# A change to a kernel

A Trainium2 kernel in raw Bass. Each change is traced through the code before it is run; then its result is given, and at the end why.

## The inputs

The reference program's inputs, by name, type and shape:

~~~text
x: float32 [8, 128, 256]
ctx_2048: float32 [8, 128, 256]
mask_Bx1x2048_fk1: float32 [8, 1, 256]
L0_attn_Wq: float32 [256, 2048]
L0_attn_Wk: float32 [256, 2048]
L0_attn_Wv: float32 [256, 4096]
L0_attn_Wo: float32 [4096, 256]
L0_attn_Wa: float32 [256, 16]
L0_attn_Wb: float32 [256, 16]
L0_attn_qcw: float32 [2048, 4]
L0_attn_qcb: float32 [2048]
L0_attn_kcw: float32 [2048, 4]
L0_attn_kcb: float32 [2048]
L0_attn_vcw: float32 [4096, 4]
L0_attn_vcb: float32 [4096]
L0_xattn_Wq: float32 [128, 128]
L0_xattn_bq: float32 [128]
L0_xattn_Wk: float32 [128, 128]
L0_xattn_bk: float32 [128]
L0_xattn_Wv: float32 [128, 128]
L0_xattn_bv: float32 [128]
L0_ffn_router_w: float32 [8, 256]
L0_ffn_shared_gate: float32 [176, 256]
L0_ffn_shared_up: float32 [176, 256]
L0_ffn_shared_down: float32 [256, 176]
L0_ffn_w_gate: float32 [8, 176, 256]
L0_ffn_w_up: float32 [8, 176, 256]
L0_ffn_w_down: float32 [8, 256, 176]
~~~

## The kernel

This version passes the check below. Parts that the changes do not touch are left out, as marked.

~~~python
from contextlib import ExitStack
import numpy as np
import concourse.bass as bass
from concourse import mybir
F32, F16, BF16 = mybir.dt.float32, mybir.dt.float16, mybir.dt.bfloat16
ACT = mybir.ActivationFunctionType
ALU = mybir.AluOpType
AX = mybir.AxisListType
P = 128
B, T, H = 8, 128, 256
CH = H // P
HK, DK, VE = 16, 128, 256
TAPS = 4
TILES = 2 + VE // P
G = 2
NB = B // G
TOK = NB * T
STEPS = HK * G
LOOPS = STEPS // 4 - 2
LEVELS = 7
XH, XD = 16, 8
NE, NI, NIH = 8, 176, 88
# ... lines 23 to 26 left out
UNITS = B * 8
LAG = 6
# ... lines 29 to 67 left out
def need(eng, sem, value):
    if isinstance(value, int) and value <= 0:
        return
    eng.wait_ge(sem, value)
# ... lines 72 to 79 left out
def build(nc, d, out):
    with ExitStack() as whole:
        def sem(name):
            return whole.enter_context(nc.semaphore(name))
        def sb(name, shape, dt, ctx=whole):
            return ctx.enter_context(nc.sbuf_tensor(name, shape, dt))
        psum = whole.enter_context(nc.psum_tensor("psum", [P, 8, 512], F32))
        bank = [psum[:, n, :] for n in range(4)]
        quad = psum[:, 4:8, :]
# ... lines 89 to 93 left out
        mv = sb("mv", [P, B, 2], F32)
        lnv = sb("lnv", [P, B], F32)
        rstd = sb("rstd", [P, B], F32)
        epsc = sb("epsc", [P, 1], F32)
        stackcol = sb("stackcol", [P, 4], F32)
        maskrow = sb("maskrow", [P, B, H], F32)
        maskcol = sb("maskcol", [P, B, 2], F32)
        wqs = sb("wqs", [P, 4, P], F32)
        wks = sb("wks", [P, 4, P], F32)
        wvt = sb("wvt", [P, P], F32)
        bvrow = sb("bvrow", [P, P], F32)
        bias5 = sb("bias5", [5, 2, 4, P], F16)
        mask5 = sb("mask5", [5, B, H], F16)
        kst = sb("kst", [P, B, 4, H], F16)
        vv = sb("vv", [P, B, 2, P], F32)
# ... lines 109 to 146 left out
        decay = lb("decay", [P, NB, 2, T], F32)
        lm = lb("lm", [P, 4, NB, 2, T], F32)
        ct = lb("ct", [P, 4, LEVELS, NB, T], F16)
        ux = lb("ux", [P, 2, NB, 2, T], F16)
        t1b = lb("t1b", [P, NB, T], F16)
        t1c = lb("t1c", [P, NB, T], F16)
        x0h = lb("x0h", [P, NB, T], F16)
        x0f = lb("x0f", [P, NB, T], F32)
        r16 = lb("r16", [P, NB, T], F16)
# ... lines 156 to 166 stand in the diff
            return sb(name, shape, dt, late)
        wgb = fb("wgb", [P, CH, NE, NI], BF16)
        wub = fb("wub", [P, CH, NE, NI], BF16)
        wdb = fb("wdb", [NIH, NE, 2, H], BF16)
        xm = fb("xm", [P, B, H], F32)
        qh = fb("qh", [P, 2, 2 * H], F16)
        qst = fb("qst", [P, 4, 2, H], F16)
        mx = fb("mx", [P, 2, 2, 4, 2], F32)
        mxs = fb("mxs", [P, 2, 2, 4, 2], F32)
        mrow = fb("mrow", [P, 2, 2, 2, 4, 32], F16)
        et = fb("et", [P, 4, 4, 2, H], F32)
        vz = fb("vz", [P, 2, 2, 4, 160], F32)
        oz = fb("oz", [P, 160], F32)
        lden = fb("lden", [P, H], F32)
# ... lines 181 to 186 stand in the diff
        sut = fb("sut", [P, CH, NI], F32)
        sdt = fb("sdt", [NIH, 2, H], F32)
        rwt = fb("rwt", [P, CH, NE], F32)
        iota8 = fb("iota8", [P, NE], F32)
        logit = fb("logit", [P, B, NE], F32)
        expl = fb("expl", [P, B, NE], F32)
        nmax = fb("nmax", [P, B], F32)
        esum = fb("esum", [P, B], F32)
        ersum = fb("ersum", [P, B], F32)
        top = fb("top", [P, B, 8], F32)
        topi = fb("topi", [P, B, 8], mybir.dt.uint32)
        topf = fb("topf", [P, B, 8], F32)
        hot = fb("hot", [P, 2, B, NE], F32)
# ... lines 200 to 208 left out
        x_loaded, consts_loaded, xattn_loaded, experts_loaded, ffn_loaded, stored = [sem(n) for n in names]
        consts_cast, eps_set, tables_loaded = sem("consts_cast"), sem("eps_set"), sem("tables_loaded")
        stats_done, aggr_done, lnvar_done, rstd_done, xn_done = [sem(n) for n in ("stats_done", "aggr_done", "lnvar_done", "rstd_done", "xn_done")]
        xt_psum, xt_high, xt_low, xt_full = [sem(n) for n in ("xt_psum", "xt_high", "xt_low", "xt_full")]
        gate_psum, gate_step, gate_act, cum_psum, gates_done = [sem(n) for n in ("gate_psum", "gate_step", "gate_act", "cum_psum", "gates_done")]
        conv_scaled, conv_set = sem("conv_scaled"), sem("conv_set")
        w_loaded, w_split, w_high = sem("w_loaded"), sem("w_split"), sem("w_high")
        wo_loaded = [sem("wo_loaded0"), sem("wo_loaded1")]
        proj, biased, tapped, silu = [sem(n) for n in ("proj", "biased", "tapped", "silu")]
        squared, norm_psum, norm_sb, norm_ln, rc_done, part_step, rows_psum, rows_sb = [sem(n) for n in (
            "squared", "norm_psum", "norm_sb", "norm_ln", "rc_done", "part_step", "rows_psum", "rows_sb")]
        exponent, decayed, kq_psum, lm_done, masked = [sem(n) for n in ("exponent", "decayed", "kq_psum", "lm_done", "masked")]
        t1b_psum, t1b_sb, uxb_psum, uxb_sb = [sem(n) for n in ("t1b_psum", "t1b_sb", "uxb_psum", "uxb_sb")]
        t1c_psum, t1c_sb, uxc_psum, uxc_sb = [sem(n) for n in ("t1c_psum", "t1c_sb", "uxc_psum", "uxc_sb")]
        x0_full, res_psum, res_sb, y0_psum, y0_sb, y_psum, y_sb, out_psum, added = [sem(n) for n in (
# ... lines 224 to 235 stand in the diff
             "eg_sig", "eg_h", "sd_psum", "de_psum", "acc_step")]
        ubank = [bank[0], bank[1]]
        ebank = [bank[2], bank[3]]
        bt, bx, ctk, cx = [quad[:, n, :] for n in range(4)]
        ybank = [cx, bt]
        rowsp = ebank[0].bitcast(BF16)[:, 0:P]
        normp = ebank[1][:, 0:2 * NB]
        pairs = [psum[:, 2 * n:2 * n + 2, :] for n in range(3)]
        avb, misc = psum[:, 6, :], psum[:, 7, :]
        order = []
        for n in range(UNITS + LAG):
            if n < UNITS:
# ... lines 248 to 258 left out
        def _(sp):
# ... lines 260 to 264 left out
            sp.dma_start(wab[:, :, 0:HK], d["L0_attn_Wa"].rearrange("(c p) n -> p c n", p=P)).then_inc(consts_loaded, 16)
            sp.dma_start(wab[:, :, HK:], d["L0_attn_Wb"].rearrange("(c p) n -> p c n", p=P)).then_inc(consts_loaded, 16)
            sp.dma_start(cw[:], d["conv_w"]).then_inc(consts_loaded, 16)
            sp.dma_start(cb[:], d["conv_b"]).then_inc(consts_loaded, 16)
            def load_w(h):
                hs_ = bass.ds(h * DK, DK)
                sp.dma_start(wraw[:, 0], d["L0_attn_Wk"].rearrange("(c p) n -> p c n", p=P)[:, :, hs_]).then_inc(w_loaded, 16)
                sp.dma_start(wraw[:, 1], d["L0_attn_Wq"].rearrange("(c p) n -> p c n", p=P)[:, :, hs_]).then_inc(w_loaded, 16)
                for v in range(2):
                    sp.dma_start(wraw[:, 2 + v], d["L0_attn_Wv"].rearrange("(c p) n -> p c n", p=P)[:, :, bass.ds(h * VE + v * P, P)]).then_inc(w_loaded, 16)
            def load_wo(h, ring):
                sp.dma_start(wo[:, ring], d["L0_attn_Wo"].rearrange("(v p) n -> p v n", p=P)[:, bass.ds(h * 2, 2), :]).then_inc(wo_loaded[ring], 16)
            def slot(k):
                a = k.at(2)
                if k.c % 2 == 0:
                    if k.i is None and k.c == -2:
# ... lines 281 to 283 left out
                    if nxt.valid():
                        need(sp, w_split, nxt.head)
                        load_w(nxt.head)
                        if nxt.c // 2 >= 2:
# ... lines 288 to 293 stand in the diff
            for dst, name in ((sgt, "shared_gate_t"), (sut, "shared_up_t"), (rwt, "router_t")):
                sp.dma_start(dst[:], d[name].rearrange("(c p) n -> p c n", p=P)).then_inc(ffn_loaded, 16)
            sp.dma_start(sdt[:], d["shared_down_t"].rearrange("(c p) n -> p c n", p=NIH)).then_inc(ffn_loaded, 16)
            sp.dma_start(iota8[:], d["iota8"]).then_inc(ffn_loaded, 16)
            for b in range(B):
                sp.wait_ge(result, b + 1)
                sp.dma_start(out_v[:, b, :], x1[:, b, :]).then_inc(stored, 16)
            sp.wait_ge(stored, 16 * B)
        @block.gpsimd
        def _(pool):
# ... lines 304 to 310 left out
            g.memset(epsc[:], EPS).then_inc(eps_set, 1)
            pool.wait_ge(consts_loaded, 16 * 7)
            g.tensor_copy(ident16[:], ident[:]).then_inc(consts_cast, 1)
# ... lines 314 to 321 stand in the diff
                if user is not None:
                    pool.wait_ge(proj, user.count(4, 8))
# ... lines 324 to 327 left out
                g.tensor_tensor(w, w, c64[:].to_broadcast([P, TILES * CH * P]), ALU.mult).then_inc(w_high, 1)
                pool.wait_ge(w_high, h * 2 + 1)
                g.tensor_tensor(wh, w, zero[:].to_broadcast([P, TILES * CH * P]), ALU.add).then_inc(w_high, 1)
                g.tensor_copy(cwh[:, ring, :, 0:TAPS], cw[:, h]).then_inc(conv_set, 1)
                g.tensor_copy(cwh[:, ring, :, TAPS], cb[:, h]).then_inc(conv_set, 1)
                pool.wait_ge(w_high, h * 2 + 2)
# ... lines 334 to 342 stand in the diff
                    if not st.valid():
                        return
                    pool.wait_ge(lm_done, st.count(2, 2))
                    need(pool, t1c_psum, st.at(-4).count(6, 6))
# ... lines 347 to 353 stand in the diff
                    g.tensor_tensor(parts[:, 0:12], rc[:], zero[:].to_broadcast([P, 12]), ALU.add).then_inc(part_step, 1)
                    pool.wait_ge(part_step, b0.count(4, 1))
                    g.tensor_tensor(rest[:], rc[:], parts[:, 0:12], ALU.subtract).then_inc(part_step, 1)
                    pool.wait_ge(part_step, b0.count(4, 2))
                    g.tensor_tensor(parts[:, 12:24], rest[:], zero[:].to_broadcast([P, 12]), ALU.add).then_inc(part_step, 1)
                    pool.wait_ge(part_step, b0.count(4, 3))
                    g.tensor_tensor(parts[:, 24:36], rest[:], parts[:, 12:24], ALU.subtract).then_inc(part_step, 1)
                if k.c % 2 == 0 and k.at(4).valid():
                    nxt = k.at(4)
# ... lines 363 to 368 stand in the diff
            pool.wait_ge(y_psum, STEPS * 2)
            pool.wait_ge(z_sb, STEPS * 2)
            pool.wait_ge(uxc_psum, STEPS * 6)
            pool.wait_ge(lm_done, STEPS * 2)
            pool.wait_ge(rows_psum, STEPS)
            pool.wait_ge(exponent, STEPS * 2)
# ... lines 375 to 388 stand in the diff
            def widen(b):
                pool.wait_ge(v_ready, 2 * b + 2)
                need(pool, o_psum, 4 * (b - 1))
                for st in range(2):
                    g.tensor_copy(vz[:, b % 2, st].rearrange("p r (g c) -> p r g c", c=40)[:, :, :, 0:XD],
                                  vv[:, b, st].rearrange("p (r g c) -> p r g c", r=4, c=XD)).then_inc(v_wide, 1)
            def split_max(h):
# ... lines 396 to 398 left out
                mr = mrow[:, h % 2].rearrange("p a g r n -> p (g r) a n")
                g.tensor_scalar(ms, m, -1.0 / WSCALE, None, ALU.mult).then_inc(max_scaled, 1)
# ... lines 401 to 403 left out
                g.tensor_tensor(mr[:, :, :, 25], ms, mr[:, :, :, 24], ALU.subtract).then_inc(max_split, 1)
            def weigh(b):
# ... lines 406 to 418 stand in the diff
                if h % 2 == 0:
                    if h // 2 + 2 < B:
# ... lines 421 to 423 left out
                    if h // 2 + 1 < B:
                        widen(h // 2 + 1)
# ... lines 426 to 442 stand in the diff
                act.wait_ge(xt_full, b + 1)
                s.activation(xth[:, :, b * T:(b + 1) * T], xt[:, :, b * T:(b + 1) * T], ACT.Copy).then_inc(xt_high, 1)
# ... lines 445 to 447 left out
            s.activation(ga[:], ga[:], ACT.Exp, scale=-1.0).then_inc(gate_act, 1)
            act.wait_ge(gate_act, 2)
            s.activation(ga[:], ga[:], ACT.Ln, bias=1.0).then_inc(gate_act, 1)
            def t1_copy(psum_sem, sb_sem, dst, src, st, upto):
                act.wait_ge(psum_sem, st.count(6, upto))
                s.activation(dst, src, ACT.Copy).then_inc(sb_sem, 1)
            def slot(k):
# ... lines 455 to 466 left out
                def bias(n):
                    if a.valid():
# ... lines 469 to 472 left out
                        s.activation(y[:, n], ubank[n % 2].rearrange("p (j t) -> p j t", j=NB), ACT.Identity,
                                     scale=cwh[:, (a.c // 2) % 2, n, TAPS - 1:TAPS],
                                     bias=cwh[:, (a.c // 2) % 2, n, TAPS:TAPS + 1]).then_inc(biased, 1)
# ... lines 476 to 490 left out
                def ycopy(hf):
                    if c.valid():
                        act.wait_ge(y_psum, c.count(2, hf + 1))
                        s.activation(pt[:, 2 * hf:2 * hf + 2], ybank[hf][:, 0:256].rearrange("p (j t) -> p j t", j=2), ACT.Copy).then_inc(y_sb, 1)
                def logs():
                    if b0.valid():
                        act.wait_ge(norm_sb, b0.count(1, 1))
                        s.activation(lnn[:], n2m[:], ACT.Ln).then_inc(norm_ln, 1)
                def rowcopy():
                    if b0.valid():
                        act.wait_ge(rows_psum, b0.count(1, 1))
                        s.activation(rows[:], rowsp, ACT.Copy).then_inc(rows_sb, 1)
                def kq_silu():
# ... lines 504 to 508 left out
                    s.activation(kq[:, r].rearrange("p j a t -> p a j t"), y[:, 0:2], ACT.Silu).then_inc(silu, 1)
                    act.wait_ge(silu, a.count(2, 1))
                    need(act, norm_psum, a.count(1, 0))
                    s.activation(sq[:], kq[:, r], ACT.Square).then_inc(squared, 1)
                def v_silu():
                    if not a.valid():
                        return
                    act.wait_ge(tapped, a.count(12, 12))
# ... lines 517 to 534 stand in the diff
                ccopy(5, 0)
                bcopy(2, 0)
                rowcopy()
                bias(1)
# ... lines 539 to 544 left out
                bias(2)
# ... lines 546 to 554 left out
                bias(3)
                k_split(3)
                ycopy(1)
# ... lines 558 to 564 stand in the diff
                s.activation(qh[:, h % 2], misc, ACT.Copy).then_inc(q_high, 1)
            def weights(n):
                gq, rp = n // 2, n % 2
                act.wait_ge(e_psum, n + 1)
                need(act, o_psum, gq - 3)
                s.activation(et[:, gq % 4, 2 * rp:2 * rp + 2].rearrange("p r a t -> p (r a t)"), pair_of("exp", n).rearrange("p r n -> p (r n)"),
                             ACT.Exp, scale=XD ** -0.5).then_inc(e_done, 1)
            def inverse(b):
# ... lines 573 to 594 stand in the diff
                s.activation(ft[:, :, cols], bank[b % 2][:, 0:H].rearrange("p (c t) -> p c t", c=CH), ACT.Copy).then_inc(ft_sb, 1)
                act.wait_ge(ft_sb, b + 1)
                s.activation(ftb[:, :, cols], ft[:, :, cols], ACT.Copy).then_inc(ftb_sb, 1)
            act.wait_ge(lg_max, 2)
            s.activation(expl[:], logit[:], ACT.Exp).then_inc(lg_exp, 1)
            for gr in range(G):
                for ih in range(2):
# ... lines 602 to 604 left out
                    s.activation(sigf[:, ih], quad[0:NIH, 0, :], ACT.Sigmoid).then_inc(sh_sig, 1)
                for n_ in range(NE * 2):
                    n = gr * NE * 2 + n_
# ... lines 608 to 633 stand in the diff
                v.tensor_tensor(xtl[:, :, cols], xt[:, :, cols], xth[:, :, cols], ALU.subtract).then_inc(xt_low, 1)
            dve.wait_ge(gate_psum, 1)
            v.tensor_copy(gz[:], bank[2][:, 0:B * 2 * HK]).then_inc(gate_step, 1)
# ... lines 637 to 640 left out
            v.tensor_copy(gcum[:].rearrange("p h b -> p b h"), bank[3][:, 0:B * HK].rearrange("p (b h) -> p b h", b=B)).then_inc(gates_done, 1)
            dve.wait_ge(gates_done, 1)
# ... lines 643 to 649 stand in the diff
                v.tensor_copy(biash, biasf).then_inc(bias_cast, 1)
                dve.wait_ge(mask_cast, 2)
                m5 = mask5[0:4].rearrange("p b n -> p (b n)")
                v.scalar_tensor_tensor(out=m5, in0=m5, scalar=stackcol[0:4, 3:4], in1=maskrow[0:4].rearrange("p b n -> p (b n)"), op0=ALU.mult, op1=ALU.add).then_inc(mask_ready, 1)
                dve.wait_ge(bias_cast, 1)
                v.tensor_copy(bias5[:], biash).then_inc(bias_cast, 1)
                dve.wait_ge(bias_cast, 2)
                v.scalar_tensor_tensor(out=bias5[0:4].rearrange("p k g n -> p (k g n)"), in0=biash[0:4].rearrange("p k g n -> p (k g n)"),
                                       scalar=stackcol[0:4, 2:3], in1=biasf[0:4].rearrange("p k g n -> p (k g n)"), op0=ALU.mult, op1=ALU.add).then_inc(bias_ready, 1)
            def slot(k):
# ... lines 660 to 707 left out
                def lmul(hf):
                    if b0.valid():
# ... lines 710 to 714 left out
                        v.tensor_tensor(lm[:, b0.c % 4, js].rearrange("p j a t -> p (j a t)"), ebank[hf], decay[:, js].rearrange("p j a t -> p (j a t)"), ALU.mult).then_inc(lm_done, 1)
                def add_out(hf):
                    if c.valid():
                        dve.wait_ge(out_psum, c.count(2, hf + 1))
                        bs = slice(4 * c.group + 2 * hf, 4 * c.group + 2 * hf + 2)
                        need(dve, added, c.at(-1).count(2, hf + 1))
                        v.tensor_tensor(x1[:, bs], x1[:, bs], ctk.rearrange("p (j n) -> p j n", j=2), ALU.add).then_inc(added, 1)
# ... lines 722 to 726 left out
                def terms():
# ... lines 728 to 731 left out
                    bs = slice(4 * b0.group, 4 * b0.group + 4)
                    v.scalar_tensor_tensor(out=rc[:, 0:8].rearrange("p (a j) -> p a j", a=2), in0=lnn[:], scalar=-0.5,
# ... lines 734 to 751 stand in the diff
                level_b(0, 1)
                level_b(1, 0)
# ... lines 754 to 765 stand in the diff
                level_c(6, 0)
                taps(2)
# ... lines 768 to 775 left out
                level_b(3, 1)
                taps(3)
# ... lines 778 to 784 stand in the diff
                v.tensor_tensor(q, q, misc.bitcast(F16)[:, 0:2 * H], ALU.add).then_inc(q_full, 1)
            def q_stack_(h):
                dve.wait_ge(q_high, h + 1)
                need(dve, e_psum, 4 * (h - 3))
                v.scalar_tensor_tensor(out=qst[:, h % 4].rearrange("p g n -> p (g n)"), in0=qh[:, h % 2], scalar=stackcol[:, 0:1], in1=misc,
                                       op0=ALU.mult, op1=ALU.add).then_inc(q_stack, 1)
            def maxima(n):
                h, g2, rp = n // 4, n // 2 % 2, n % 2
                dve.wait_ge(max_psum, n + 1)
# ... lines 794 to 817 stand in the diff
            dve.wait_ge(lg_psum, 1)
            dve.wait_ge(ffn_loaded, 80)
            v.tensor_copy(logit[:].rearrange("p b e -> p (b e)"), bank[2][:, 0:B * NE]).then_inc(lg_sb, 1)
# ... lines 821 to 825 left out
            v.tensor_reduce(esum[:], expl[:], AX.X, ALU.add).then_inc(route, 1)
# ... lines 827 to 829 left out
            v.tensor_tensor(expl[:], expl[:], ersum[:].unsqueeze(2).to_broadcast([P, B, NE]), ALU.mult).then_inc(route, 1)
# ... lines 831 to 876 left out
        def _(pe):
# ... lines 878 to 896 left out
            def slot(k):
# ... lines 898 to 1048 left out
                def y1(hf):
# ... lines 1050 to 1053 left out
                    for jj in range(2):
                        j = 2 * hf + jj
                        mm = t.matmul(ybank[hf][:, jj * P:(jj + 1) * P], r16[:, j], y0s[:, j], start=False, stop=True, skip_group_check=True)
                    mm.then_inc(y_psum, 1)
                def outp(hf):
# ... lines 1059 to 1061 left out
                    pe.wait_ge(z_sb, c.count(2, hf + 1))
                    if hf == 0:
                        pe.wait_ge(res_sb, c.count(2, 2))
                    else:
                        pe.wait_ge(added, c.count(2, 1))
                    for jj in range(2):
                        j = 2 * hf + jj
# ... lines 1069 to 1095 stand in the diff
                c_t1(4, 0)
                b_first(1)
                b_t1(1, 0)
# ... lines 1099 to 1143 left out
            pe.wait_ge(z_sb, STEPS * 2)
            pe.wait_ge(lm_done, STEPS * 2)
            pe.wait_ge(tapped, STEPS * 12)
# ... lines 1147 to 1167 stand in the diff
                pe.wait_ge(q_stack, h + 1)
                pair_free("max", n)
                for tt in range(2):
                    for rr in range(2):
                        ps = slice(32 * (2 * rp + rr), 32 * (2 * rp + rr) + 32)
                        mm = t.matmul(pair_of("max", n)[:, rr, tt * H:(tt + 1) * H], qst[ps, h % 4, g2, tt * P:(tt + 1) * P], kst[ps, b, gq, :], start=True, stop=True)
                mm.then_inc(max_psum, 1)
            def turn_max(h):
                pe.wait_ge(max_split, 2 * h + 2)
                need(pe, q_stack, min(h + 3, 2 * B))
                need(pe, q_full, h)
                for g2 in range(2):
                    for tt in range(2):
                        o = g2 * H + tt * P
                        mm = t.transpose(misc.bitcast(F16)[:, o:o + P], mrow[:, h % 2, tt, g2].rearrange("p r n -> p (r n)"), ident16[:])
                mm.then_inc(row_psum, 1)
            def energies(n):
                h, g2, rp = n // 4, n // 2 % 2, n % 2
                b, gq = h // 2, h % 2 * 2 + g2
                pe.wait_ge(q_full, h + 1)
                pair_free("exp", n)
                for st in range(2):
                    for rr in range(2):
# ... lines 1191 to 1228 stand in the diff
                pe.wait_ge(xn_done, 2 * B + b + 1)
                need(pe, ft_sb, b - 1)
                for c in range(CH):
                    mm = t.transpose(bank[b % 2][:, c * P:(c + 1) * P], xn[:, b, c * P:(c + 1) * P], ident[:])
                mm.then_inc(ft_psum, 1)
            for b in range(B):
                pe.wait_ge(ft_sb, b + 1)
                for c in range(CH):
                    mm = t.matmul(bank[2][:, b * NE:(b + 1) * NE], ft[:, c, b * T:(b + 1) * T], rwt[:, c, :], start=(c == 0), stop=(c == CH - 1))
# ... lines 1238 to 1284 left out
def kernel(**inputs):
# ... lines 1286 to 1304 left out
    bias = np.zeros((5, 2, 4, P), np.float32)
# ... lines 1306 to 1334 left out
~~~

## The check

Each version is built for the chip and then run in the instruction-level simulator with its race detector on. The run must end, and the outputs must be finite and agree with the reference within bounds. A version can fail by a data race, a semaphore race, a deadlock, NaN or inf, wrong values, a read of memory that it has not written, or a refusal by the build. The simulator fills memory that was never written with NaN and refuses most reads of bytes that still belong to an earlier tile.

## Change 1, to the kernel above

~~~diff
--- before.py
+++ after.py
@@ -156,11 +156,10 @@
         y0s = lb("y0s", [P, NB, T], F16)
         pt = lb("pt", [P, NB, T], F32)
         zz = lb("zz", [P, 2, NB, H], F32)
-        ctxs = ct[:, 2:4].rearrange("p r l j t -> p (r l j t)")[:, 0:2 * B * H].bitcast(F32).rearrange("p (b n) -> p b n", b=B)
-        kh = x0f[:].rearrange("p j t -> p (j t)").bitcast(F16).rearrange("p (h n) -> p h n", h=2)
-        zrow = zz[0:5].rearrange("p r j n -> p (r j n)")
-        biasf = zrow[:, 0:8 * P].rearrange("p (k g n) -> p k g n", k=2, g=4)
-        biash = zrow[:, 8 * P:12 * P].bitcast(F16).rearrange("p (k g n) -> p k g n", k=2, g=4)
+        ctxs = ct[:, 0:2].rearrange("p r l j t -> p (r l j t)")[:, 0:2 * B * H].bitcast(F32).rearrange("p (b n) -> p b n", b=B)
+        kh = y[:, 0].rearrange("p j t -> p (j t)").bitcast(F16).rearrange("p (h n) -> p h n", h=2)
+        biasf = y[0:5, 1:3].rearrange("p n j t -> p (n j t)").rearrange("p (k g n) -> p k g n", k=2, g=4)
+        biash = y[0:5, 3].rearrange("p j t -> p (j t)").bitcast(F16).rearrange("p (k g n) -> p k g n", k=2, g=4)
         loop.close()
         late = ExitStack()
         def fb(name, shape, dt):
@@ -181,6 +180,7 @@
         rden = fb("rden", [P, 2, H], F32)
         rmask = fb("rmask", [P, 2, H], F32)
         oadd = fb("oadd", [P, 2, H], F32)
+        num = fb("num", [P, 2, H], F32)
         ft = fb("ft", [P, CH, B * T], F32)
         ftb = fb("ftb", [P, CH, B * T], BF16)
         sgt = fb("sgt", [P, CH, NI], F32)
@@ -224,12 +224,12 @@
             "x0_full", "res_psum", "res_sb", "y0_psum", "y0_sb", "y_psum", "y_sb", "out_psum", "added")]
         z_psum, z_sb = sem("z_psum"), sem("z_sb")
         xdone, result = sem("xdone"), sem("result")
-        kv_names = ("ctx_masked", "mask_cast", "mask_ready", "bias_cast", "bias_ready", "k_psum", "k_high", "k_stack", "v_psum", "v_ready")
-        ctx_masked, mask_cast, mask_ready, bias_cast, bias_ready, k_psum, k_high, k_stack, v_psum, v_ready = [sem(n) for n in kv_names]
+        kv_names = ("ctx_loaded", "bias_loaded", "ctx_masked", "mask_cast", "mask_ready", "bias_cast", "bias_ready", "k_psum", "k_high", "k_stack", "v_psum", "v_ready")
+        ctx_loaded, bias_loaded, ctx_masked, mask_cast, mask_ready, bias_cast, bias_ready, k_psum, k_high, k_stack, v_psum, v_ready = [sem(n) for n in kv_names]
         x_names = ("x_masked", "q_psum", "q_high", "q_stack", "max_psum", "max_done", "max_scaled", "max_split", "row_psum", "q_full",
-                   "e_psum", "e_done", "o_psum", "den_ln", "den_exp", "den_masked", "o_scaled", "late_set", "v_wide")
+                   "e_psum", "e_done", "o_psum", "den_ln", "den_exp", "den_masked", "num_sb", "o_scaled", "late_set", "v_wide")
         (x_masked, q_psum, q_high, q_stack, max_psum, max_done, max_scaled, max_split, row_psum, q_full,
-         e_psum, e_done, o_psum, den_ln, den_exp, den_masked, o_scaled, late_set, v_wide) = [sem(n) for n in x_names]
+         e_psum, e_done, o_psum, den_ln, den_exp, den_masked, num_sb, o_scaled, late_set, v_wide) = [sem(n) for n in x_names]
         (ft_psum, ft_sb, ftb_sb, lg_psum, lg_sb, lg_max, lg_exp, route, sh_psum, sh_sig, sh_h, eg_psum, eg_sig, eg_h, sd_psum, de_psum,
          acc_step) = [sem(n) for n in (
              "ft_psum", "ft_sb", "ftb_sb", "lg_psum", "lg_sb", "lg_max", "lg_exp", "route", "sh_psum", "sh_sig", "sh_h", "eg_psum",
@@ -288,6 +288,10 @@
                             sp.wait_ge(z_psum, nxt.at(-4).count(2, 4))
                         load_wo(nxt.head, (nxt.c // 2) % 2)
             slots(sp, slot)
+            sp.wait_ge(silu, STEPS * 2)
+            sp.dma_start(biasf, d["xbias"]).then_inc(bias_loaded, 16)
+            sp.wait_ge(t1c_psum, (STEPS - 2) * 6)
+            sp.dma_start(ctxs, d["ctx_2048"].rearrange("b p s -> p b s")).then_inc(ctx_loaded, 16)
             sp.wait_ge(added, STEPS * 2)
             sp.wait_ge(tapped, STEPS * 12)
             sp.wait_ge(xdone, B)
@@ -314,8 +318,8 @@
             g.tensor_copy(identb[:], ident[:]).then_inc(consts_cast, 1)
             g.tensor_scalar(ident64[:], ident[:], 64.0, None, ALU.mult).then_inc(consts_cast, 1)
             g.tensor_scalar(cw[:], cw[:], 1.0 / WSCALE, None, ALU.mult).then_inc(conv_scaled, 1)
-            for dst, src in ((ctxs, d["ctx_2048"].rearrange("b p s -> p b s")), (maskrow[:], d["mask_row"].partition_broadcast(P)),
-                             (wks[:], d["xk"]), (wvt[:], d["xv"]), (stackcol[:], d["stackcol"]), (biasf, d["xbias"]),
+            for dst, src in ((maskrow[:], d["mask_row"].partition_broadcast(P)),
+                             (wks[:], d["xk"]), (wvt[:], d["xv"]), (stackcol[:], d["stackcol"]),
                              (bvrow[:], d["bv_row"].partition_broadcast(P)), (maskcol[:], d["mask_col"]), (wqs[:], d["xq"])):
                 g.dma_start(dst, src).then_inc(xattn_loaded, 16)
             def split(h, ring, user):
@@ -334,9 +338,6 @@
                 g.tensor_tensor(wlo[:, ring].rearrange("p n c t -> p (n c t)"), w, wh, ALU.subtract).then_inc(w_split, 1)
             pool.wait_ge(conv_scaled, 3)
             split(0, 0, None)
-            pool.wait_ge(xattn_loaded, 16 * 9)
-            for b in range(B):
-                g.tensor_tensor(ctxs[:, b], ctxs[:, b], maskrow[:, b], ALU.mult).then_inc(ctx_masked, 1)
             def slot(k):
                 b, b0 = k, k.at(1)
                 def cut(st, levels_):
@@ -347,7 +348,14 @@
                     for l in levels_:
                         g.tensor_tensor(ct[:, st.c % 4, l], lm[:, st.c % 4, :, 0, :],
                                         levels[:, l, :].unsqueeze(1).to_broadcast([P, NB, T]), ALU.mult).then_inc(masked, 1)
+                def mask_ctx(half):
+                    if k.i is None and k.c == STEPS - 1:
+                        pool.wait_ge(ctx_loaded, 16)
+                        pool.wait_ge(xattn_loaded, 16 * 7)
+                        for bb in range(4 * half, 4 * half + 4):
+                            g.tensor_tensor(ctxs[:, bb], ctxs[:, bb], maskrow[:, bb], ALU.mult).then_inc(ctx_masked, 1)
                 cut(b, range(2, 4))
+                mask_ctx(0)
                 if b0.valid():
                     pool.wait_ge(rc_done, b0.count(2, 2))
                     need(pool, rows_psum, b0.count(1, 0))
@@ -363,6 +371,7 @@
                     first = k.i is None and k.c <= -2
                     split(nxt.head, (nxt.c // 2) % 2, None if first else nxt.at(-4))
                 cut(b, range(4, LEVELS))
+                mask_ctx(1)
                 cut(b0, range(0, 2))
             slots(pool, slot)
             pool.wait_ge(added, STEPS * 2)
@@ -375,14 +384,12 @@
             pool.wait_ge(squared, STEPS)
             pool.wait_ge(masked, STEPS * LEVELS)
             pool.wait_ge(w_split, HK)
-            g.dma_start(wgb[:], d["wg_t"].rearrange("(c p) e i -> p c e i", p=P)).then_inc(experts_loaded, 16)
-            g.dma_start(wub[:], d["wu_t"].rearrange("(c p) e i -> p c e i", p=P)).then_inc(experts_loaded, 16)
-            g.dma_start(wdb[:], d["wd_t"].rearrange("e (c p) h -> p e c h", p=NIH)).then_inc(experts_loaded, 16)
-            g.memset(mrow[:], 0.0).then_inc(late_set, 1)
-            g.memset(vz[:], 0.0).then_inc(late_set, 1)
-            g.memset(oz[:], 0.0).then_inc(late_set, 1)
-            pool.wait_ge(late_set, 3)
-            g.memset(oz[:].rearrange("p (g c) -> p g c", c=40)[:, :, 0:XD], 1.0).then_inc(late_set, 1)
+            pool.wait_ge(v_psum, B)
+            pool.wait_ge(k_stack, 2 * B)
+            def load_experts():
+                g.dma_start(wgb[:], d["wg_t"].rearrange("(c p) e i -> p c e i", p=P)).then_inc(experts_loaded, 16)
+                g.dma_start(wub[:], d["wu_t"].rearrange("(c p) e i -> p c e i", p=P)).then_inc(experts_loaded, 16)
+                g.dma_start(wdb[:], d["wd_t"].rearrange("e (c p) h -> p e c h", p=NIH)).then_inc(experts_loaded, 16)
             def mask_x(b):
                 pool.wait_ge(xn_done, B + b + 1)
                 g.tensor_tensor(xm[:, b], xn[:, b], maskrow[:, b], ALU.mult).then_inc(x_masked, 1)
@@ -406,13 +413,24 @@
                 pool.wait_ge(den_exp, b + 1)
                 need(pool, o_scaled, b - 1)
                 g.tensor_tensor(rmask[:, b % 2], rden[:, b % 2], maskrow[:, b], ALU.mult).then_inc(den_masked, 1)
+                pool.wait_ge(den_masked, b + 1)
+                pool.wait_ge(num_sb, b + 1)
+                need(pool, xdone, b - 1)
+                g.tensor_tensor(oadd[:, b % 2], num[:, b % 2], rmask[:, b % 2], ALU.mult).then_inc(o_scaled, 1)
             def add_x(b):
                 pool.wait_ge(o_scaled, b + 1)
                 g.tensor_tensor(x1[:, b], x1[:, b], oadd[:, b % 2], ALU.add).then_inc(xdone, 1)
             mask_x(0)
             mask_x(1)
+            g.memset(mrow[:], 0.0).then_inc(late_set, 1)
+            g.memset(vz[:], 0.0).then_inc(late_set, 1)
+            g.memset(oz[:], 0.0).then_inc(late_set, 1)
+            pool.wait_ge(late_set, 3)
+            g.memset(oz[:].rearrange("p (g c) -> p g c", c=40)[:, :, 0:XD], 1.0).then_inc(late_set, 1)
             widen(0)
             for h in range(2 * B):
+                if h == 3:
+                    load_experts()
                 if h >= 4 and h % 2 == 0:
                     weigh(h // 2 - 2)
                 split_max(h)
@@ -426,17 +444,17 @@
             for b in (B - 2, B - 1):
                 weigh(b)
                 add_x(b)
-        def norm_act(act, n):
-            act.wait_ge(aggr_done, B * (n + 1))
+        def norm_act(act, n, bs):
+            act.wait_ge(aggr_done, (0, B, B, 2 * B)[n] + bs.stop)
             if n == 0:
                 act.wait_ge(eps_set, 1)
-            nc.scalar.activation(lnv[:], mv[:, :, 1], ACT.Ln, bias=epsc[:, 0:1]).then_inc(lnvar_done, 1)
+            nc.scalar.activation(lnv[:, bs], mv[:, bs, 1], ACT.Ln, bias=epsc[:, 0:1]).then_inc(lnvar_done, 1)
             act.wait_ge(lnvar_done, n + 1)
-            nc.scalar.activation(rstd[:], lnv[:], ACT.Exp, scale=-0.5).then_inc(rstd_done, 1)
+            nc.scalar.activation(rstd[:, bs], lnv[:, bs], ACT.Exp, scale=-0.5).then_inc(rstd_done, 1)
         @block.scalar
         def _(act):
             s = nc.scalar
-            norm_act(act, 0)
+            norm_act(act, 0, slice(0, B))
             for b in range(B):
                 act.wait_ge(xt_psum, b + 1)
                 s.activation(xt[:, :, b * T:(b + 1) * T], bank[b % 2][:, 0:H].rearrange("p (c t) -> p c t", c=CH), ACT.Copy).then_inc(xt_full, 1)
@@ -517,18 +535,23 @@
                     need(act, z_psum, a.at(-2).count(2, 2))
                     s.activation(vt[:, a.c % 2], y[:, 2:4].rearrange("p a j t -> p a (j t)"), ACT.Silu).then_inc(silu, 1)
                 def k_split(n):
-                    if k.i is None and k.c in (-2, -1):
-                        bb = (k.c + 2) * 4 + n
+                    if k.i is None and k.c >= STEPS - 1:
+                        bb = (k.c - STEPS + 1) * 4 + n
                         for hh in range(2):
                             act.wait_ge(k_psum, 2 * bb + hh + 1)
                             need(act, k_stack, 2 * bb + hh - 1)
-                            s.activation(kh[:, hh], quad[:, 2 + hh, :], ACT.Copy).then_inc(k_high, 1)
+                            s.activation(kh[:, hh], bank[2 + hh], ACT.Copy).then_inc(k_high, 1)
+                def first_norm():
+                    if k.i is None and k.c == STEPS:
+                        s.preload_act_table_set("natural_log_exp_and_others")
+                        norm_act(act, 1, slice(0, NB))
                 zcopy(0)
                 ccopy(4, 0)
                 bcopy(1, 0)
                 logs()
                 ccopy(4, 1)
                 bias(0)
+                first_norm()
                 k_split(0)
                 bcopy(1, 1)
                 zcopy(1)
@@ -558,7 +581,7 @@
                 kq_silu()
                 v_silu()
             slots(act, slot)
-            norm_act(act, 1)
+            norm_act(act, 2, slice(NB, B))
             def q_split(h):
                 act.wait_ge(q_psum, h + 1)
                 need(act, q_stack, h - 1)
@@ -573,22 +596,23 @@
                 act.wait_ge(o_psum, 4 * b + 4)
                 need(act, den_exp, b)
                 s.activation(lden[:], avb[:, H:2 * H], ACT.Ln).then_inc(den_ln, 1)
+                need(act, o_scaled, b - 1)
+                s.activation(num[:, b % 2], avb[:, 0:H], ACT.Copy).then_inc(num_sb, 1)
                 act.wait_ge(den_ln, b + 1)
                 need(act, den_masked, b - 1)
                 s.activation(rden[:, b % 2], lden[:], ACT.Exp, scale=-1.0).then_inc(den_exp, 1)
-            s.preload_act_table_set("natural_log_exp_and_others")
             q_split(0)
             q_split(1)
             for n in range(UNITS + LAG):
                 if n >= LAG:
                     weights(n - LAG)
-                if n % 4 == 3 and n // 4 + 2 < 2 * B:
-                    q_split(n // 4 + 2)
                 m = n - LAG - 10
                 if m >= 0 and m % 8 == 0:
                     inverse(m // 8)
+                if n >= 4 and n % 4 == 0 and n // 4 + 1 < 2 * B:
+                    q_split(n // 4 + 1)
             inverse(B - 1)
-            norm_act(act, 2)
+            norm_act(act, 3, slice(0, B))
             for b in range(B):
                 act.wait_ge(ft_psum, b + 1)
                 cols = slice(b * T, (b + 1) * T)
@@ -608,26 +632,30 @@
                     act.wait_ge(eg_psum, n + 1)
                     need(act, eg_h, n - 1)
                     s.activation(sig[:, n % 2], quad[0:NIH, 2 * (n % 2), :], ACT.Sigmoid).then_inc(eg_sig, 1)
-        def norm_dve(dve, n):
+        def moments(dve, n, bs):
             v = nc.vector
-            for b in range(B):
+            done = (0, B, B, 2 * B)[n]
+            for b in range(bs.start, bs.stop):
                 if n == 0:
                     dve.wait_ge(x_loaded, 16 * B)
-                elif n == 1:
-                    dve.wait_ge(added, STEPS * 2)
+                elif n < 3:
+                    dve.wait_ge(added, (STEPS - 2 + n) * 2)
                 else:
                     dve.wait_ge(xdone, b + 1)
                 v.bn_stats(stats[:, b], x1[:, b]).then_inc(stats_done, 1)
-            for b in range(B):
-                dve.wait_ge(stats_done, n * B + b + 1)
+            for b in range(bs.start, bs.stop):
+                dve.wait_ge(stats_done, done + b + 1)
                 v.bn_aggr(mv[:, b], stats[:, b]).then_inc(aggr_done, 1)
+        def normalize(dve, n, bs):
+            v = nc.vector
             dve.wait_ge(rstd_done, n + 1)
-            for b in range(B):
+            for b in range(bs.start, bs.stop):
                 v.tensor_scalar(xn[:, b], x1[:, b], mv[:, b, 0:1], rstd[:, b:b + 1], ALU.subtract, ALU.mult).then_inc(xn_done, 1)
         @block.vector
         def _(dve):
             v = nc.vector
-            norm_dve(dve, 0)
+            moments(dve, 0, slice(0, B))
+            normalize(dve, 0, slice(0, B))
             for b in range(B):
                 cols = slice(b * T, (b + 1) * T)
                 dve.wait_ge(xt_high, b + 1)
@@ -643,7 +671,8 @@
             dve.wait_ge(gate_step, 2)
             v.tensor_tensor(gcol[:].rearrange("p h b -> p b h"), gl[:, :, HK:], gcum[:].rearrange("p h b -> p b h"), ALU.subtract).then_inc(gates_done, 1)
             def prepare_rows():
-                dve.wait_ge(xattn_loaded, 16 * 9)
+                dve.wait_ge(xattn_loaded, 16 * 7)
+                dve.wait_ge(bias_loaded, 16)
                 v.memset(mask5[:], 1.0).then_inc(mask_cast, 1)
                 dve.wait_ge(mask_cast, 1)
                 v.tensor_copy(mask5[0:4], maskrow[0:4]).then_inc(mask_cast, 1)
@@ -734,18 +763,16 @@
                                            in1=gcum[:, b0.head, bs].unsqueeze(1).to_broadcast([P, 2, NB]), op0=ALU.mult, op1=ALU.add).then_inc(rc_done, 1)
                     v.scalar_tensor_tensor(out=rc[:, 8:12], in0=lnn[:, 0], scalar=-0.5, in1=gcol[:, b0.head, bs], op0=ALU.mult, op1=ALU.add).then_inc(rc_done, 1)
                 def kv_stack(n):
-                    if not (k.i is None and k.c in (-2, -1)):
-                        return
-                    bb = (k.c + 2) * 4 + n
-                    if bb == 0:
-                        prepare_rows()
+                    if not (k.i is None and k.c >= STEPS - 1):
+                        return
+                    bb = (k.c - STEPS + 1) * 4 + n
                     for hh in range(2):
                         dve.wait_ge(k_high, 2 * bb + hh + 1)
                         v.scalar_tensor_tensor(out=kst[:, bb, 2 * hh:2 * hh + 2].rearrange("p g n -> p (g n)"), in0=kh[:, hh], scalar=stackcol[:, 1:2],
-                                               in1=quad[:, 2 + hh, :], op0=ALU.mult, op1=ALU.add).then_inc(k_stack, 1)
+                                               in1=bank[2 + hh], op0=ALU.mult, op1=ALU.add).then_inc(k_stack, 1)
                     dve.wait_ge(v_psum, bb + 1)
                     for st in range(2):
-                        v.scalar_tensor_tensor(out=vv[:, bb, st], in0=bvrow[:], scalar=maskcol[:, bb, st:st + 1], in1=quad[:, 0, st * P:(st + 1) * P],
+                        v.scalar_tensor_tensor(out=vv[:, bb, st], in0=bvrow[:], scalar=maskcol[:, bb, st:st + 1], in1=bank[0][:, st * P:(st + 1) * P],
                                                op0=ALU.mult, op1=ALU.add).then_inc(v_ready, 1)
                 level_b(0, 0)
                 floor()
@@ -754,12 +781,18 @@
                 terms()
                 level_c(4, 0)
                 taps(0)
+                if k.i is None and k.c == STEPS - 2:
+                    prepare_rows()
+                if k.i is None and k.c == STEPS:
+                    moments(dve, 1, slice(0, NB))
                 kv_stack(0)
                 level_b(1, 1)
                 level_c(4, 1)
                 level_b(2, 0)
                 level_c(5, 0)
                 taps(1)
+                if k.i is None and k.c == STEPS:
+                    normalize(dve, 1, slice(0, NB))
                 kv_stack(1)
                 level_c(5, 1)
                 level_b(2, 1)
@@ -778,7 +811,7 @@
                 kv_stack(3)
                 add_out(1)
             slots(dve, slot)
-            norm_dve(dve, 1)
+            moments(dve, 2, slice(NB, B))
             def q_full_(h):
                 dve.wait_ge(row_psum, h + 1)
                 q = qst[:, h % 4].rearrange("p g n -> p (g n)")
@@ -794,24 +827,18 @@
                 need(dve, max_scaled, h - 1)
                 v.tensor_reduce(mx[:, h % 2, g2, 2 * rp:2 * rp + 2].rearrange("p r a -> p (r a)"),
                                 pair_of("max", n).rearrange("p r (a s) -> p (r a) s", a=2), AX.X, ALU.max).then_inc(max_done, 1)
-            def scale_out(b):
-                dve.wait_ge(den_masked, b + 1)
-                dve.wait_ge(o_psum, 4 * b + 4)
-                need(dve, xdone, b - 1)
-                v.tensor_tensor(oadd[:, b % 2], avb[:, 0:H], rmask[:, b % 2], ALU.mult).then_inc(o_scaled, 1)
             q_stack_(0)
+            normalize(dve, 2, slice(NB, B))
             q_stack_(1)
             for n in range(UNITS + LAG + 12):
                 if n < UNITS:
                     maxima(n)
                 if n % 4 == 1 and 1 <= n // 4 <= 2 * B:
                     q_full_(n // 4 - 1)
-                if n % 4 == 3 and n // 4 + 2 < 2 * B:
-                    q_stack_(n // 4 + 2)
-                m = n - LAG - 11
-                if m >= 0 and m % 8 == 0 and m // 8 < B:
-                    scale_out(m // 8)
-            norm_dve(dve, 2)
+                if n >= 4 and n % 4 == 0 and n // 4 + 1 < 2 * B:
+                    q_stack_(n // 4 + 1)
+            moments(dve, 3, slice(0, B))
+            normalize(dve, 3, slice(0, B))
             for b in range(B):
                 dve.wait_ge(xn_done, 2 * B + b + 1)
                 v.tensor_tensor(x1[:, b], x1[:, b], xn[:, b], ALU.add).then_inc(acc_step, 1)
@@ -1069,27 +1096,26 @@
                         mm = t.matmul(ctk[:, jj * H:(jj + 1) * H], pt[:, j], zz[:, c.c % 2, j], start=True, stop=True)
                     mm.then_inc(out_psum, 1)
                 def kv(n):
-                    if not (k.i is None and k.c in (-2, -1)):
-                        return
-                    bb = (k.c + 2) * 4 + n
+                    if not (k.i is None and k.c >= STEPS - 1):
+                        return
+                    bb = (k.c - STEPS + 1) * 4 + n
                     pe.wait_ge(ctx_masked, bb + 1)
                     if bb == 0:
                         pe.wait_ge(mask_ready, 1)
                         pe.wait_ge(bias_ready, 1)
+                        pe.wait_ge(lm_done, STEPS * 2)
+                        pe.wait_ge(z_sb, STEPS * 2 - 1)
                     for hh in range(2):
                         need(pe, k_stack, 2 * (bb - 1) + hh + 1)
                         for g2 in range(2):
-                            o = quad[:, 2 + hh, g2 * H:(g2 + 1) * H]
+                            o = bank[2 + hh][:, g2 * H:(g2 + 1) * H]
                             t.matmul(o, wks[:, 2 * hh + g2], ctxs[:, bb], start=True, stop=False)
                             mm = t.matmul(o, bias5[:, 1, 2 * hh + g2], mask5[:, bb], start=False, stop=True)
                         mm.then_inc(k_psum, 1)
                     need(pe, v_ready, 2 * bb)
                     for st in range(2):
-                        mm = t.matmul(quad[:, 0, st * P:(st + 1) * P], ctxs[:, bb, st * P:(st + 1) * P], wvt[:], start=True, stop=True)
+                        mm = t.matmul(bank[0][:, st * P:(st + 1) * P], ctxs[:, bb, st * P:(st + 1) * P], wvt[:], start=True, stop=True)
                     mm.then_inc(v_psum, 1)
-                if k.i is None and k.c == 0:
-                    pe.wait_ge(v_ready, 2 * B)
-                    pe.wait_ge(k_stack, 2 * B)
                 b_first(0)
                 z(0)
                 norms()
@@ -1147,21 +1173,24 @@
             pe.wait_ge(added, STEPS * 2)
             pe.wait_ge(y_sb, STEPS * 2)
             pe.wait_ge(uxb_sb, STEPS * 8)
+            pe.wait_ge(v_ready, 2 * B)
+            pe.wait_ge(k_stack, 2 * B)
             def pair_free(kind, n):
                 user = freed(kind, n)
                 if user is not None:
                     pe.wait_ge(max_done if user[0] == "max" else e_done, user[1] + 1)
-            def q_proj(h):
+            def q_proj(h, g2):
                 b, hh = h // 2, h % 2
-                pe.wait_ge(x_masked, b + 1)
-                need(pe, q_stack, h)
-                if h >= 3:
-                    pe.wait_ge(q_full, h - 2)
-                for g2 in range(2):
-                    o = misc[:, g2 * H:(g2 + 1) * H]
-                    t.matmul(o, wqs[:, 2 * hh + g2], xm[:, b], start=True, stop=False)
-                    mm = t.matmul(o, bias5[0:4, 0, 2 * hh + g2], mask5[0:4, b], start=False, stop=True)
-                mm.then_inc(q_psum, 1)
+                if g2 == 0:
+                    pe.wait_ge(x_masked, b + 1)
+                    need(pe, q_stack, h)
+                    if h >= 3:
+                        pe.wait_ge(q_full, h - 2)
+                o = misc[:, g2 * H:(g2 + 1) * H]
+                t.matmul(o, wqs[:, 2 * hh + g2], xm[:, b], start=True, stop=False)
+                mm = t.matmul(o, bias5[0:4, 0, 2 * hh + g2], mask5[0:4, b], start=False, stop=True)
+                if g2 == 1:
+                    mm.then_inc(q_psum, 1)
             def top_scores(n):
                 h, g2, rp = n // 4, n // 2 % 2, n % 2
                 b, gq = h // 2, h % 2 * 2 + g2
@@ -1191,38 +1220,41 @@
                         ps = slice(32 * (2 * rp + rr), 32 * (2 * rp + rr) + 32)
                         mm = t.matmul(pair_of("exp", n)[:, rr, st * H:(st + 1) * H], kst[ps, b, gq, st * P:(st + 1) * P], qst[ps, h % 4, g2, :], start=True, stop=True)
                 mm.then_inc(e_psum, 1)
-            def values(gn):
+            def values(gn, st):
                 b, gq = gn // 4, gn % 4
-                pe.wait_ge(e_done, 2 * gn + 2)
-                if gq == 0:
-                    pe.wait_ge(v_wide, 2 * b + 2)
-                    need(pe, o_scaled, b)
-                    need(pe, den_ln, b)
-                    if b == 0:
-                        pe.wait_ge(late_set, 4)
-                for st in range(2):
-                    for r in range(4):
-                        ps = slice(32 * r, 32 * r + 32)
-                        t.matmul(avb[ps, 0:H], vz[:, b % 2, st, r, 32 * gq:32 * gq + 32], et[:, gn % 4, r, st], start=(gq == 0 and st == 0), stop=False, skip_group_check=True)
-                    for r in range(4):
-                        ps = slice(32 * r, 32 * r + 32)
-                        mm = t.matmul(avb[ps, H:2 * H], oz[:, 32 * gq:32 * gq + 32], et[:, gn % 4, r, st], start=False, stop=(gq == 3 and st == 1), skip_group_check=True)
-                mm.then_inc(o_psum, 1)
-            q_proj(0)
-            q_proj(1)
-            for n in range(UNITS + LAG):
+                if st == 0:
+                    pe.wait_ge(e_done, 2 * gn + 2)
+                    if gq == 0:
+                        pe.wait_ge(v_wide, 2 * b + 2)
+                        need(pe, num_sb, b)
+                        need(pe, den_ln, b)
+                        if b == 0:
+                            pe.wait_ge(late_set, 4)
+                for r in range(4):
+                    ps = slice(32 * r, 32 * r + 32)
+                    t.matmul(avb[ps, 0:H], vz[:, b % 2, st, r, 32 * gq:32 * gq + 32], et[:, gn % 4, r, st], start=(gq == 0 and st == 0), stop=False, skip_group_check=True)
+                for r in range(4):
+                    ps = slice(32 * r, 32 * r + 32)
+                    mm = t.matmul(avb[ps, H:2 * H], oz[:, 32 * gq:32 * gq + 32], et[:, gn % 4, r, st], start=False, stop=(gq == 3 and st == 1), skip_group_check=True)
+                if st == 1:
+                    mm.then_inc(o_psum, 1)
+            for h in range(2):
+                for g2 in range(2):
+                    q_proj(h, g2)
+            for n in range(UNITS + LAG + 3):
                 if n < UNITS:
                     top_scores(n)
-                if n >= LAG:
+                if LAG <= n < UNITS + LAG:
                     energies(n - LAG)
+                m = n - LAG - 3
+                if m >= 0:
+                    values(m // 2, m % 2)
                 if n % 4 == 1 and 1 <= n // 4 <= 2 * B:
                     turn_max(n // 4 - 1)
                 if n % 4 == 3 and n // 4 + 2 < 2 * B:
-                    q_proj(n // 4 + 2)
-                m = n - LAG - 3
-                if m >= 0 and m % 2 == 0:
-                    values(m // 2)
-            values(4 * B - 1)
+                    q_proj(n // 4 + 2, 0)
+                if n >= 4 and n % 4 == 0 and n // 4 + 1 < 2 * B:
+                    q_proj(n // 4 + 1, 1)
             pe.wait_ge(ffn_loaded, 80)
             pe.wait_ge(experts_loaded, 48)
             for b in range(B):
~~~

### Trace

1. Hunks in order.
- Aliases: `ctxs` moves from `ct[:, 2:4]` to `ct[:, 0:2]`; `kh` to `y[:, 0]`; `biasf` to `y[0:5, 1:3]`; `biash` to `y[0:5, 3]`.
- New late buffer `num`; new semaphores `ctx_loaded`, `bias_loaded`, `num_sb`.
- SP: two loads after its slots. Pool: 7 xattn loads instead of 9, masking moved to slot `STEPS - 1`, extra waits, later memsets and expert loads, and the `oadd` multiply.
- Norms: split into `moments`/`normalize`, with indices 0 to 3 and batch slices.
- K/V work: slots -2, -1 become 31 and 32; `quad` banks become `bank[0]`, `bank[2]`, `bank[3]`.
- Attention: `q_proj` and `values` cut in halves; `q_split`/`q_stack_` at other `n`; ACT copies `avb` to `num`.

2. Alias shapes. `y[:, 0:2]` is stored as `p a j t` with 4x128 per n. As F32, `y[:, 0]` is 512 words = 1024 F16 = 2x512. `y[0:5, 1:3]` is 1024 words = 2·4·128. `biash` is 1024 F16. `ctxs` needs 4096 F16 of the 7168 in two ring slots. The declaration of `y` is left out, and the sizes agree with F32.

3. Is `y` idle when `biasf` lands? SP does `sp.wait_ge(silu, STEPS * 2)`, 64. Each step gives two increments, one from `y[:, 0:2]` and one from `y[:, 2:4]`; ACT waited on `tapped` first. Step 31 is `a = k.at(2)` in slot 29, and slots 30 on have no valid `a`. `prepare_rows` in DVE slot 30 waits `bias_loaded` 16, which depends on slot 29 only. `kh` is first written in slot 31 and occupies another quarter of `y`.

4. Is `ct[:, 0:2]` idle? It holds `c % 4` in 0, 1, last used by steps 28 and 29. `t1c_psum >= (STEPS - 2) * 6` = 180 is step 29's sixth increment, the same quantity as Pool's reuse guard `st.at(-4).count(6, 6)`. Steps 30 and 31 use slots 2, 3. The overlap question closes on the 180.

5. Masking. Pool slot 31 waits `ctx_loaded` 16 and `xattn_loaded` 112; the tuple lists maskrow, wks, wvt, stackcol, bvrow, maskcol, wqs = 7 loads. All cuts of Pool's slot 30 stand before `mask_ctx(0)` in slot 31, so PE slot 30 can supply the 180. Step 31's levels 4 to 6 come after `mask_ctx(0)` and are needed by stage c in slot 32. No circular wait is visible.

6. K/V slots. `bb = (k.c - 31) * 4 + n`: slot 31 gives 0..3, slot 32 gives 4..7. The slot driver is left out; -2..3, 24 loop slots and 28..32 fit `LOOPS = 6`, and stage c at `k.at(-1)` ends at 32.
Banks 2, 3: PE waits `lm_done` 64; `lmul` handles `b0`, so step 31 finishes in slot 30. Bank 0: `z_sb >= 63` covers the first half of step 31's z, copied by ACT at the head of slot 31. The z definition is left out; if half 1 uses bank 1, the minus one is exact. Projection use of bank 0 ended in slot 29.
Within K/V, PE waits `k_stack` 2(bb-1)+hh+1 before rewriting bank 2+hh, and `v_ready` 2bb before bank 0. DVE reads bank 2+hh only after ACT's `k_high`; ACT may then be on the other bank. No collision follows.

7. Do these waits deadlock now that b and c stages are live? ACT `k_split(n)` and DVE `kv_stack(n)` stand beside `bias(n)` and `taps(n)`. PE `kv(0)` needs only slot-30 products, Pool's masks and ACT's first copy. `kv(1)` needs DVE's previous stack. The exact PE call places are left out; no printed edge goes backward.

8. Norm counts. `stats_done`: n=1 waits 9..12, n=2 13..16, n=3 17..24. `aggr_done` on ACT: 8, 12, 16, 24. `rstd_done`: 1..4. `xn_done` reaches 12, 16, 24, so `mask_x` (9..16) and the final transposes (17..24) agree.
`added` at n=1 is 31·2 = 62: step 30, the last of group 0, complete. Step 31 changes `x1[4:8]`, disjoint from `x1[0:4]`. In slot 32 DVE's `moments` precedes `kv_stack(0)`, ACT's `first_norm` precedes `k_split(0)`, and `normalize` follows `taps(1)`. ACT's copies before it need PE only. Closed.

9. Late memory. Before the first Pool late write: `v_psum` 8 (last reader of `ctxs`) and `k_stack` 16 (last reader of `kh`, after DVE's reads of `biasf`, `biash`). `mask_x(0)` needs `xn_done` 9, given in slot 32, so Pool does not wait on q work. PE adds `v_ready` 16 and `k_stack` 16 before banks 0 to 3 are reused as pairs. The memsets still precede `widen(0)` with `late_set` 3; experts load at h=3 into their own buffers. `num` is 2·256·4 = 2048 bytes; hidden declarations prevent a total.

10. Start of attention. DVE: `moments(2)`, `q_stack_(0)`, `normalize(2)`, `q_stack_(1)`. ACT `norm_act(2)` needs aggr 16, then `q_split(0)`, fed by `q_proj(0)` from x_masked 1. `mask_x(1)` needs 10, already present. Closed.

11. `q_proj` halves. Half 0 of head 2 is at n=3, half 1 at n=4; `turn_max(0)` at n=5. Generally 4h-5, 4h-4, then turn at 4h-3, with the previous turn at 4h-7. Nothing else writes bank 7 between. Half 0's accumulation is closed before half 1's start flag clears the bank bits; the Trainium skill's PSUM page says only bits, not data, are cleared. ACT and DVE take head h at n=4h-4. At n=8, ACT's `weights(2)` needs `energies(2)`, which PE issues at n=8 before `q_proj(3, 1)`. `q_proj(3, 0)` at n=7 needs `q_full` 1, from DVE n=5.

12. `values` halves. Half st of gn runs at n = 2gn+9+st; the last is m=63, n=72, and the range ends there. `e_done` 2gn+2 comes from ACT n=2gn+7. Does the later `o_psum` block Pool's `widen`? At h=2, `widen(2)` needs `o_psum` 4, from n=16; `turn_max(3)` is at n=17. In general 4h+8 against 4h+9: tight, but `values` is called before `turn_max`. `inverse(0)` at ACT n=16 needs `o_psum` 4 from PE n=16, before `q_proj(5, 1)`. `values(4, 0)` at n=17 then needs `num_sb` 1 and `den_ln` 1. Ordered. `inverse(6)` is at n=64, against `values(27, 1)` at 64.
Other groups between the halves go to other banks, so bank 6's bits survive.

13. `oadd`. Pool waits `den_masked` b+1, `num_sb` b+1, `xdone` b-1. `num[b % 2]` is rewritten after `o_scaled` b-1, i.e. b-2 consumed. Pool operands `num`, `rmask`, `oadd` are all SBUF, which suits GpSimd's lack of PSUM access (the Trainium skill's PSUM page). ACT is now the only reader of `avb`, and PE waits both of its reads. The final `weigh`/`add_x` pairs satisfy `xdone` if the left-out even-h lines add each b, as the final pair implies.

14. Weighing. No printed line gives a fault. The riskiest new access is V's write to `bank[0]` in slot 31, closed by `pe.wait_ge(z_sb, STEPS * 2 - 1)` provided z half 0 is the one in that bank; next is the one-iteration margin between `widen` and `turn_max`, closed by the call order. Left-out PE placements and the SBUF total remain as risk. The forecast is that the version passes.

Verdict before the run: it passes the check (chance of passing: 74 in 100).

### Result

The version passed the check. It also gave the right result on a Trainium2 chip.

## Why change 1 passed

A near version failed with a data race:

~~~text
PsumBankConflict: PSUM bank conflict (core 0): Activation READ(psum) and the earlier DVE READ(psum) both use PSUM bank 6, partitions 0-31, and nothing orders them: the earlier instruction is DVE instruction #1244 and engine Activation is only synchronized with DVE instructions through #1242.
Prior Instruction I-4196 : DVE TensorCopy wait:S[o_psum]>=4 out=[dt.float32@num_set:[[512, 128], [1, 256]]] in=[dt.float32@psum_set+3072:[[4096, 128], [1, 256]]]  update:S[num_sb]++1
[cut]
~~~

From that version to this one:

~~~diff
--- before.py
+++ after.py
@@ -597,4 +597,6 @@
                 need(act, den_exp, b)
                 s.activation(lden[:], avb[:, H:2 * H], ACT.Ln).then_inc(den_ln, 1)
+                need(act, o_scaled, b - 1)
+                s.activation(num[:, b % 2], avb[:, 0:H], ACT.Copy).then_inc(num_sb, 1)
                 act.wait_ge(den_ln, b + 1)
                 need(act, den_masked, b - 1)
@@ -826,8 +828,4 @@
                 v.tensor_reduce(mx[:, h % 2, g2, 2 * rp:2 * rp + 2].rearrange("p r a -> p (r a)"),
                                 pair_of("max", n).rearrange("p r (a s) -> p (r a) s", a=2), AX.X, ALU.max).then_inc(max_done, 1)
-            def copy_num(b):
-                dve.wait_ge(o_psum, 4 * b + 4)
-                need(dve, o_scaled, b - 1)
-                v.tensor_copy(num[:, b % 2], avb[:, 0:H]).then_inc(num_sb, 1)
             q_stack_(0)
             normalize(dve, 2, slice(NB, B))
@@ -836,7 +834,4 @@
                 if n < UNITS:
                     maxima(n)
-                m = n - LAG - 10
-                if m >= 0 and m % 8 == 0 and m // 8 < B:
-                    copy_num(m // 8)
                 if n % 4 == 1 and 1 <= n // 4 <= 2 * B:
                     q_full_(n // 4 - 1)
~~~

The change splits the use of `avb`, bank 6: the denominator goes through `Ln`, and the numerator goes to `num`. Both reads become ready at the same count, `o_psum` 4b+4. The near version put them on two engines. DVE waited `o_psum` and ran `v.tensor_copy(num[:, b % 2], avb[:, 0:H])`, while ACT ran `s.activation(lden[:], avb[:, H:2 * H], ACT.Ln)`. Nothing ordered them. The message names the DVE TensorCopy that updates `num_sb` and an Activation read of bank 6. That read is likely the `Ln`, as its instruction is not printed.

The message states that the pair is a conflict although both only read. The Trainium skill's PSUM page agrees: two engines on one bank and quadrant collide, reads against reads included, even at disjoint columns.

This version issues `s.activation(num[:, b % 2], avb[:, 0:H], ACT.Copy)` right after the `Ln` on the same engine. PE refills the bank only after `need(pe, num_sb, b)` and `need(pe, den_ln, b)`.

In the kernel before the change, DVE also read `avb`, but `scale_out` waited `den_masked`, which follows `den_exp` and so the `Ln`. Pool cannot read PSUM, so moving the multiply there required the copy.

The trace in hindsight. The forecast was right. Step 13 decided the risky place: "ACT is now the only reader of `avb`, and PE waits both of its reads". It did not say why one reader matters, namely that two engines' reads of one bank collide, and step 14 ranked `bank[0]` and the `widen` margin above it.

The recount agrees on `t1c_psum` 180, `xn_done` 12, 16 and 24, `values` ending at n=72, and `o_psum` 4 at n=16 against `turn_max(3)` at n=17.

Steps 2, 6, 7 and 13 rested on left-out lines: the declaration of `y`, the bank of z, the PE call places, and the even-h calls. The pass settles these for the simulator, and the space total with them.

To carry over. When one PSUM bank's consumer is split into two reads, check that they share an engine or have a semaphore between them, since reads by ACT and DVE at disjoint columns of one bank and quadrant still collide.
